# A change to a kernel

A Trainium2 kernel in raw Bass. Each change is traced through the code before it is run; then its result is given, and at the end why.

## The inputs

From the reference program:

~~~python
kernel_name = 'mk_conv_preact_d2_conv_nchw64_6a3e99'
_drawn_inputs = setup_inputs
def setup_inputs(seed: int = 0):
    np.random.seed(seed)
    _w = jnp.asarray
    def _rec_inputs():
        import jax
        import jax.numpy as jnp
        _gk = jax.random.key(seed)
        x = -0.000125 + 0.9999 * jax.random.normal(jax.random.fold_in(_gk, 1), (32, 64, 128, 128), jnp.float32)
        return x
    x = _rec_inputs()
    def _L0_conv_setup():
        import jax, jax.numpy as jnp
        import numpy as np
        from jax import lax
        B, CIN, H, W = (32, 64, 128, 128)
        COUT, K = (64, 3)
        STRIDE, PADDING = (1, 1)
        def _ste_binarize(v):
            clipped = jnp.clip(v, -1.0, 1.0)
            return lax.stop_gradient(jnp.sign(v) - clipped) + clipped
        key = jax.random.key(seed)
        kx, kw = jax.random.split(key)
        x = jax.random.normal(kx, (B, CIN, H, W), dtype=jnp.float32)
        weight = jax.random.uniform(kw, (COUT, CIN, K, K), dtype=jnp.float32) * 0.001
        return {'x': x, 'weight': weight}
    _L0_conv_all = _L0_conv_setup()
    _L0_conv_in = {k: v for k, v in _L0_conv_all.items() if k in ('weight', )}
    del _L0_conv_all
    def _L1_conv_setup():
        import jax, jax.numpy as jnp
        import numpy as np
        key = jax.random.key(seed)
        k0, k1, k2, k3 = jax.random.split(key, 4)
        B, dim, H, W = (8, 64, 256, 256)
        hidden = int(dim * 2.0)
        c2 = hidden * 2
        ps = 8
        x = jax.random.normal(k0, (B, dim, H, W), jnp.float32)
        w_in = jax.random.normal(k1, (c2, dim), jnp.float32) * 0.05
        w_dw = jax.random.normal(k2, (c2, 1, 3, 3), jnp.float32) * 0.05
        fft_params = jnp.ones((c2, 1, 1, ps, ps // 2 + 1), jnp.float32)
        w_out = jax.random.normal(k3, (dim, hidden), jnp.float32) * 0.05
        return {'x': x, 'w_in': w_in, 'w_dw': w_dw, 'fft_params': fft_params, 'w_out': w_out}
    _L1_conv_all = _L1_conv_setup()
    _L1_conv_in = {k: v for k, v in _L1_conv_all.items() if k in ('w_in', 'w_dw', 'fft_params', 'w_out', )}
    del _L1_conv_all
    return {
        "x": x,
        "L0_conv_weight": _L0_conv_in["weight"],
        "L1_conv_w_in": _L1_conv_in["w_in"],
        "L1_conv_w_dw": _L1_conv_in["w_dw"],
        "L1_conv_fft_params": _L1_conv_in["fft_params"],
        "L1_conv_w_out": _L1_conv_in["w_out"],
    }
def setup_inputs(seed=0):
    import zlib
    import numpy as np
    out = dict(_drawn_inputs(seed))
    spreads = {'L1_conv_fft_params': (1.0, 0.6)}
    factors = {'L1_conv_w_in': 8.0, 'L1_conv_w_dw': 8.0, 'L1_conv_w_out': 8.0}
    for name, (base, spread) in spreads.items():
        noise = np.random.default_rng([zlib.crc32(name.encode()), seed]).standard_normal(out[name].shape)
        drawn = base * np.exp(spread * noise) if base else spread * noise
        out[name] = jnp.asarray(drawn.astype(out[name].dtype))
    for name, factor in factors.items():
        out[name] = (out[name] * factor).astype(out[name].dtype)
    return out
~~~

## The kernel

This version passes the check below. Parts that the changes do not touch are left out, as marked.

~~~python
from contextlib import ExitStack
import concourse.bass as bass
from concourse import mybir
F32 = mybir.dt.float32
BF16 = mybir.dt.bfloat16
ALU = mybir.AluOpType
ACT = mybir.ActivationFunctionType
B, C, H, W = 32, 64, 128, 128
HID = 128
PS = 8
STRIPS = H // PS
STEPS = STRIPS // 2
# ... lines 13 to 33 stand in the diff
        out.append(("mean", b + 1, 0))
    if j == SPREAD_SLOT:
        out.append(("spread", b + 1, 0))
    return [w for w in out if 0 <= w[1] < B]
def bank_uses():
    number, n = {}, 0
    for b in range(-1, B + 1):
# ... lines 41 to 50 stand in the diff
    return number
USES = bank_uses()
USES_PER_IMAGE = USES[2, 0, "P0"] - USES[1, 0, "P0"]
class Image:
    def __init__(self, v, like):
        self.v, self.like = v, like
    def count(self, per_image, more, d=0):
        return self.v * per_image + (per_image * d + more)
    def use(self, j, name):
        b, j = (self.like, j) if j >= 0 else (self.like - 1, j + STRIPS)
        return (self.v - self.like) * USES_PER_IMAGE + USES[b, j, name]
    def strip(self, j):
        return self.v * STRIPS + j
    def has(self, j):
        return 0 <= self.like * STRIPS + j < B * STRIPS
def reached(value):
    return max(value, 0) if isinstance(value, int) else value
def over_images(eng, slot, before=None):
    for j in range(STRIPS):
        slot(Image(-1, -1), j)
    if before:
        before()
    for j in range(STRIPS):
        slot(Image(0, 0), j)
    with eng.Fori(0, (B - 4) // 2) as i:
        for parity in (1, 2):
            for j in range(STRIPS):
                slot(Image(i * 2 + parity, parity), j)
    for b in range(B - 3, B):
        for j in range(STRIPS):
            slot(Image(b, b), j)
    for j in range(4):
        slot(Image(B, B), j)
def preact_layers(nc, x, w0, w_in, w_dw, fft, w_out, square, pick, out):
    ctx = ExitStack()
    with ctx:
        def sb(name, shape, dt=F32):
            return ctx.enter_context(nc.sbuf_tensor(name, shape, dt))
        def sem(name):
            return ctx.enter_context(nc.semaphore(name))
        X = [sb(f"X{i}", [128, H // 2, W]) for i in range(2)]
        spectra = sb("spectra", [128, STEPS, TILES, 128])
        signs = sb("signs", [128, H // 2 + 2, W + 2], BF16)
        copied_h = sb("copied_h", [128, 2, 2, 2 * HID])
# ... lines 95 to 103 stand in the diff
        diagonals = sb("diagonals", [128, 2, max(PE_TAPS), 128])
        w_in_sb = sb("w_in_sb", [128, 2 * HID])
        w_dw_sb = sb("w_dw_sb", [128, 2, TAPS])
        w_out_sb = sb("w_out_sb", [128, C])
        w_conv = sb("w_conv", [128, TAPS, 128], BF16)
        moments = sb("moments", [128, 2 * STEPS, 6])
        mean_var = sb("mean_var", [128, 2])
        neg_mean = sb("neg_mean", [128, 1])
        stat = sb("stat", [128, 8])
        power = sb("power", [128, 1])
        rstd = sb("rstd", [128, 1])
        w0_sb = X[1][:, 0:5, :].rearrange("p a b -> p (a b)")[:, 0:TAPS * C].rearrange("p (t c) -> p t c", t=TAPS)
        fft_sb = X[1][0:5 * PS, 8:10, :].rearrange("p a b -> p (a b)")
        pick_sb = X[1][0:5 * PS, 10, :]
        sums = [ctx.enter_context(nc.psum_tensor(f"sums{c}", [128, PS, W], F32)) for c in range(2)]
        mixed_h = [ctx.enter_context(nc.psum_tensor(f"mixed_h{i}", [128, 2, 256], F32)) for i in range(2)]
        fresh = ctx.enter_context(nc.psum_tensor("fresh", [128, 4, W], F32))
        side = ctx.enter_context(nc.psum_tensor("side", [128, 512], F32))
        weights_in = sem("weights_in")
        cleared = sem("cleared")
        signs_cleared = sem("signs_cleared")
        tables_raw = sem("tables_raw")
        tables = sem("tables")
        diagonals_done = sem("diagonals_done")
        conv_signs = sem("conv_signs")
        x_in = [sem(f"x_in{k}") for k in range(STEPS)]
# ... lines 130 to 135 stand in the diff
        signed = sem("signed")
        with_eps = sem("with_eps")
        rstd_done = sem("rstd_done")
        step_normed = sem("step_normed")
        mixed = sem("mixed")
        copied = sem("copied")
        framed = sem("framed")
        fresh_full = sem("fresh_full")
        kept = sem("kept")
        haloed = sem("haloed")
# ... lines 146 to 151 stand in the diff
            return {k: (a - img.like, part) for k, a, part in side_work(img.like, j)}
        def taps_done(img, j, c, n=None):
            ops = [2 * (TAPS - p) for p in PE_TAPS]
            n = ops[c] if n is None else n
# ... lines 156 to 162 stand in the diff
                             (w_dw_sb[:, :, :], w_dw.rearrange("(c p) t -> p c t", p=HID))):
                sp.dma_start(dst, src).then_inc(weights_in, 16)
            for h in range(2):
                sp.dma_start(w0_sb[64 * h:64 * h + 64], w0).then_inc(weights_in, 16)
                sp.dma_start(w_in_sb[64 * h:64 * h + 64, :], w_in).then_inc(weights_in, 16)
            def image_of(dram, img, d):
                first = 1 if img.like + d > 0 else 0
                part = dram[first:B][bass.ds(img.v + (d - first), 1)]
                return part.rearrange("a c (h r) w -> (a h) c (r w)", h=2)
            def load(img, d, k):
                sp.wait_ge(stored[k], reached(img.count(32, 0, d - 1)))
                for h in range(2):
                    src = image_of(x, img, d)
                    sp.dma_start(X[(img.like + d) % 2][64 * h:64 * h + 64, PS * k:PS * k + PS, :]
                                 .rearrange("p r w -> p (r w)"),
                                 src[h, :, k * CHUNK:(k + 1) * CHUNK]).then_inc(x_in[k], 16)
            for k in range(STEPS):
                load(Image(-1, -1), 1, k)
            def slot(img, j):
                if j >= LOAD_FROM and img.like + 2 < B:
                    if img.like == -1 and j == LOAD_FROM:
                        sp.wait_ge(tables_raw, 1)
                        sp.wait_ge(conv_signs, 2)
                        sp.wait_ge(own, 1)
                    load(img, 2, j - LOAD_FROM)
                if img.like >= 0 and j < STEPS - (STRIPS - LOAD_FROM) and img.like + 1 < B:
                    load(img, 1, j + STRIPS - LOAD_FROM)
                if img.has(j - 4):
# ... lines 191 to 197 stand in the diff
                                 .rearrange("p r w -> p (r w)")).then_inc(stored[k], 16)
            over_images(sp, slot)
            for k in range(STEPS):
                sp.wait_ge(stored[k], 32 * B)
        @block.gpsimd
        def _(pool):
            nc.gpsimd.memset(signs[:], 0.0).then_inc(signs_cleared, 1)
            nc.gpsimd.memset(power[:], -0.5).then_inc(signs_cleared, 1)
            nc.gpsimd.memset(zeros[:], 0.0).then_inc(signs_cleared, 1)
            def frame(img, j, u):
                m = img.count(4 * STRIPS, 4 * j + u)
                pool.wait_ge(copied, reached(m + 1))
                if u % 2 == 0:
                    pool.wait_ge(fresh_full, reached(img.count(4 * STRIPS, 4 * (j - 2) + 2 * (u // 2) + 2)))
                if img.like == 0 and j == 0 and u == 0:
                    pool.wait_ge(tables, 1)
                for i in range(2):
# ... lines 215 to 244 stand in the diff
        @block.scalar
        def _(act):
            act.wait_ge(weights_in, 16 * 9)
            act.wait_ge(cleared, 2)
            for h in range(2):
                nc.scalar.activation(w_conv[64 * h:64 * h + 64, :, 64 * h:64 * h + 64], w0_sb[64 * h:64 * h + 64],
                                     ACT.Sign).then_inc(conv_signs, 1)
            def keep(use, dst):
                act.wait_ge(side_full, reached(use))
                nc.scalar.copy(dst, side[:, :].rearrange("p (t f) -> p t f", t=4)).then_inc(side_free, 1)
            def keep_pixels(img, j, q, c):
# ... lines 256 to 290 stand in the diff
                        Xa = X[(img.like + d) % 2]
                        act.wait_ge(centred, reached(img.count(1, 1, d)))
                        if img.like == -1:
                            act.wait_ge(signs_cleared, 3)
                        sign_part(img, d, 0)
                        nc.scalar.activation(signs[64:128, 0, 1:W + 1], Xa[0:64, H // 2 - 1, :], ACT.Sign,
                                             bias=neg_mean[0:64, 0:1]).then_inc(signed, 1)
                        nc.scalar.activation(signs[0:64, H // 2 + 1, 1:W + 1], Xa[64:128, 0, :], ACT.Sign,
# ... lines 299 to 310 stand in the diff
                if q == 0:
                    pe.wait_ge(side_free, reached(step_use(Image(img.v + 1, img.like + 1) if after else img, j % STRIPS)))
                for u in (2 * q, 2 * q + 1):
                    pe.wait_ge(copied, reached(img.count(4 * STRIPS, 4 * j + u - 1)))
                    for i in range(2):
                        last = nc.tensor.matmul(mixed_h[u % 2][:, i, :], spectra[64 * h:64 * h + 64, k, 2 * u + i, :],
                                                w_in_sb[64 * h:64 * h + 64, :], start=True, stop=True)
                    last.then_inc(mixed, 1)
            def pixels(img, j, q, c):
                pe.wait_ge(framed, reached(img.count(4 * STRIPS, 4 * j + 2 * q + 2)))
                pe.wait_ge(kept, reached(img.count(4 * STRIPS, 4 * j + 2 * q + c)))
                for t in range(4):
                    last = nc.tensor.matmul(fresh[:, t, :], filtered[:, j % 2, 4 * q + t, HID * c:HID * c + HID],
# ... lines 324 to 334 stand in the diff
                                                plane[:, j % RING, c, 4 * q + n // 3:4 * q + n // 3 + 4, n % 3:n % 3 + W],
                                                start=(n == 0), stop=(n == PE_TAPS[c] - 1))
                last.then_inc(started, 1)
            def side_bank(use):
                pe.wait_ge(side_free, reached(use - 1))
            def project(img, j, q):
                s = (j - 4) % STRIPS
                h = s // STEPS
                side_bank(img.use(j, f"P{q}"))
                pe.wait_ge(gated, reached(img.strip(j - 3)))
                nc.tensor.matmul(side[64 * h:64 * h + 64, :], w_out_sb[:, :], gate[:, (j - 4) % 2, 512 * q:512 * q + 512],
                                 start=True, stop=True).then_inc(side_full, 1)
            def turn(img, j, d, k, i):
                side_bank(img.use(j, f"T{i}"))
                if i == 0:
                    pe.wait_ge(step_normed, reached(img.count(STEPS, k + 1, d)))
                for t in range(4):
                    last = nc.tensor.transpose(side[:, 128 * t:128 * t + 128], normed[:, 4 * i + t, :], ident)
                last.then_inc(side_full, 1)
            def spectrum(img, j, i):
                side_bank(img.use(j, f"D{i}"))
                pe.wait_ge(side_free, reached(img.use(j, f"T{i}")))
                for t in range(4):
                    last = nc.tensor.matmul(side[:, 128 * t:128 * t + 128], turned[:, 4 * i + t, :], to_spectrum,
                                            start=True, stop=True)
                last.then_inc(side_full, 1)
            def conv(img, j, d, k, i):
                side_bank(img.use(j, f"C{i}"))
                pe.wait_ge(signed, reached(img.count(STEPS + 2, min(k + 1, STEPS - 1) + 3, d)))
                row = PS * k + 4 * i
                for tap in range(TAPS):
                    dy, dx = tap // 3, tap % 3
                    last = nc.tensor.matmul(side[:, :], w_conv[:, tap, :], signs[:, row + dy:row + dy + 4, dx:dx + W],
                                            start=(tap == 0), stop=(tap == TAPS - 1))
                last.then_inc(side_full, 1)
            def group_mean(img, j, name, col, which, d):
                side_bank(img.use(j, name))
                pe.wait_ge(own_moments, reached(img.count(3, which, d)))
# ... lines 373 to 382 stand in the diff
                    turn(img, j, *parts["step"], 0)
                if "conv" in parts:
# ... lines 385 to 417 stand in the diff
            nc.vector.memset(plane[:], 0.0).then_inc(cleared, 1)
            dve.wait_ge(weights_in, 16 * 9)
            for c in range(2):
                for n in range(PE_TAPS[c]):
                    nc.vector.tensor_scalar(diagonals[:, c, n, :], ident, w_dw_sb[:, c, n:n + 1], None,
                                            ALU.mult).then_inc(diagonals_done, 1)
            dve.wait_ge(tables_raw, 1)
            nc.vector.tensor_copy(gains[:, :], side[:, 0:256]).then_inc(tables, 1)
            def chunk_moments(Xa, k, i):
                return nc.vector.bn_stats(moments[:, 2 * k + i, :],
# ... lines 428 to 451 stand in the diff
                nc.vector.tensor_tensor(stat[:, 1:2], side[:, 0:1], mean_var[:, 0:1], ALU.subtract).then_inc(side_free, 1)
# ... lines 453 to 458 stand in the diff
                nc.vector.tensor_copy(stat[:, 5:6], side[:, 0:1]).then_inc(side_free, 1)
            def normalise(img, j, d, k):
                dve.wait_ge(rstd_done, reached(img.count(1, 1, d)))
                dve.wait_ge(own, reached(img.count(3, 3, d)))
                if k > 0:
                    dve.wait_ge(side_full, reached(img.use(j - 1, "T1")))
                elif img.like + d > 0:
# ... lines 466 to 483 stand in the diff
                    rows = sums[c][:, 4 * q:4 * q + 4, :]
                    nc.vector.scalar_tensor_tensor(
# ... lines 486 to 525 stand in the diff
    import numpy as np
    y, x = np.meshgrid(np.arange(PS), np.arange(PS), indexing="ij")
    basis, pick = [], []
    for v in range(PS // 2 + 1):
        for u in range(PS):
            paired = v in (0, PS // 2)
            if paired and u > PS // 2:
                continue
            angle = 2 * np.pi * (u * y + v * x) / PS
            own = np.zeros((PS, PS // 2 + 1))
            if paired:
                own[u, v] += 0.5
                own[-u % PS, v] += 0.5
            else:
                own[u, v] = 1
            if paired and u in (0, PS // 2):
# ... lines 542 to 579 left out
~~~

## The check

Each version is built for the chip and then run in the instruction-level simulator with its race detector on. The run must end, and the outputs must be finite and agree with the reference within bounds. A version can fail by a data race, a semaphore race, a deadlock, NaN or inf, wrong values, a read of memory that it has not written, or a refusal by the build. The simulator fills memory that was never written with NaN and refuses most reads of bytes that still belong to an earlier tile. The race detector takes semaphore waits and drains, with what follows from them, as order. Queue order serves between TensorE's matmuls and transposes, except in the row-tile case below; on another engine it does not order a compute instruction's write after an earlier compute instruction's read, whatever the distance. It also counts as data races, when nothing orders them, two engines on one PSUM bank and 32-partition quadrant, reads included; two matmuls from different row tiles of one tiling mode into one bank and quadrant; and two Pool instructions in which different Q7 cores both read or both write the same 16 partitions, the cores being counted from each operand's start partition. A wait on an engine's compute instruction covers its earlier compute instructions. Most reads of SBUF or PSUM bytes last written under another tensor's name are refused, padding included.

## Change 1, to the kernel above

~~~diff
--- before.py
+++ after.py
@@ -13,21 +13,25 @@
 CHUNK = PS * W
 TILES = PS
 TAPS = 9
-PE_TAPS = (3, 2)
+PE_TAPS = (2, 2)
 RING = 4
 EPS = 1e-5
-STAT_FROM, CONV_FROM, STEP_FROM, LOAD_FROM = 14, 6, 14, 13
-MEAN_SLOT, SPREAD_SLOT = 5, 13
+STAT_FROM, CONV_FROM, STEP_FROM, LOAD_FROM = 14, 6, 15, 13
+MEAN_SLOT, SPREAD_SLOT = 5, 14
 def side_work(b, j):
     out = []
     if j >= STEP_FROM:
         out.append(("step", b + 1, j - STEP_FROM))
+    if j < STEP_FROM - STEPS:
+        out.append(("step", b, j + STRIPS - STEP_FROM))
+    if j >= STAT_FROM:
         out.append(("stat", b + 2, j - STAT_FROM))
-    if j < STEP_FROM - STEPS:
-        out.append(("step", b, j + 16 - STEP_FROM))
-        out.append(("stat", b + 1, j + 16 - STAT_FROM))
+    if j < STAT_FROM - STEPS:
+        out.append(("stat", b + 1, j + STRIPS - STAT_FROM))
     if CONV_FROM <= j < CONV_FROM + STEPS:
         out.append(("conv", b + 1, j - CONV_FROM))
+    if CONV_FROM <= j - 1 < CONV_FROM + STEPS:
+        out.append(("late", b + 1, j - 1 - CONV_FROM))
     if CONV_FROM <= j + 1 < CONV_FROM + STEPS:
         out.append(("sign", b + 1, j + 1 - CONV_FROM))
     if j == MEAN_SLOT:
@@ -41,10 +45,10 @@
         for j in range(STRIPS):
             kinds = [k for k, _, _ in side_work(b, j)]
             project = 4 <= b * STRIPS + j < B * STRIPS + 4
-            for name, there in (("P0", project), ("T0", "step" in kinds), ("C0", "conv" in kinds),
-                                ("T1", "step" in kinds), ("P1", project), ("D0", "step" in kinds),
-                                ("C1", "conv" in kinds), ("D1", "step" in kinds), ("M", "mean" in kinds),
-                                ("S0", "spread" in kinds), ("S1", "spread" in kinds)):
+            for name, there in (("T0", "step" in kinds), ("C0", "conv" in kinds), ("T1", "step" in kinds),
+                                ("P0", project), ("M", "mean" in kinds), ("S0", "spread" in kinds),
+                                ("S1", "spread" in kinds), ("D0", "step" in kinds), ("P1", project),
+                                ("D1", "step" in kinds), ("C1", "conv" in kinds)):
                 if there:
                     n += 1
                     number[b, j, name] = n
@@ -95,9 +99,12 @@
         filtered = sb("filtered", [128, 2, TILES, 2 * HID])
         plane = sb("plane", [128, RING, 2, PS + 2, W + 2])
         gate = sb("gate", [128, 2, CHUNK])
+        second = sb("second", [128, CHUNK])
+        from_side = sb("from_side", [128, 512])
+        projected = sb("projected", [128, 512])
         normed = sb("normed", [128, TILES, 128])
         turned = sb("turned", [128, TILES, 128])
-        zeros = sb("zeros", [128, 2, W])
+        zeros = sb("zeros", [128, 1, 1])
         sq = sb("sq", [128, 4, 128])
         ident, average, to_spectrum, to_pixels = (sq[:, i, :] for i in range(4))
         gains = sb("gains", [128, 2 * HID])
@@ -130,6 +137,8 @@
         stored = [sem(f"stored{k}") for k in range(STEPS)]
         side_full = sem("side_full")
         side_free = sem("side_free")
+        x1_done = sem("x1_done")
+        result_done = sem("result_done")
         own_moments = sem("own_moments")
         own = sem("own")
         centred = sem("centred")
@@ -146,6 +155,7 @@
         started = sem("started")
         tapped = sem("tapped")
         gelu_done = sem("gelu_done")
+        second_kept = sem("second_kept")
         gated = sem("gated")
         block = ctx.enter_context(nc.Block())
         def normal_parts(img, j):
@@ -156,7 +166,7 @@
             return img.count(sum(ops) * STRIPS, sum(ops) * j + (ops[0] if c else 0) + n)
         def step_use(img, j):
             k = j % STEPS
-            return img.use(k - (16 - STEP_FROM) if k >= 16 - STEP_FROM else k - 16 + STEP_FROM, "D1")
+            return img.use(k - (STRIPS - STEP_FROM), "D1")
         @block.sync
         def _(sp):
             for dst, src in ((sq[:, :, :], square), (pick_sb, pick), (fft_sb, fft), (w_out_sb[:, :], w_out),
@@ -191,7 +201,7 @@
                     s = (j - 4) % STRIPS
                     par = (img.like if j >= 4 else img.like - 1) % 2
                     h, k = s // STEPS, s % STEPS
-                    sp.wait_ge(side_free, reached(img.use(j, "P1")))
+                    sp.wait_ge(result_done, reached(img.count(2 * STRIPS, 2 * (j - 4) + 2)))
                     dst = image_of(out, img, 0 if j >= 4 else -1)
                     sp.dma_start(dst[h, :, k * CHUNK:(k + 1) * CHUNK],
                                  X[par][64 * h:64 * h + 64, PS * k:PS * k + PS, :]
@@ -215,30 +225,71 @@
                     last = nc.gpsimd.tensor_tensor(filtered[:, j % 2, 2 * u + i, :], copied_h[:, u % 2, i, :],
                                                    gains[:, :], ALU.mult)
                 last.then_inc(framed, 1)
-            def halo(img, j):
-                s, ring = j % STRIPS, j % RING
+            def put(dst, row):
+                return nc.gpsimd.tensor_tensor(dst, row, zeros[:, :, :].to_broadcast([128, 2, W]), ALU.subtract)
+            def halo_above(img, j):
+                pool.wait_ge(kept, reached(img.count(4 * STRIPS, 4 * j + 2)))
+                if j % STRIPS:
+                    put(plane[:, (j - 1) % RING, :, PS + 1, 1:W + 1], plane[:, j % RING, :, 1, 1:W + 1]).then_inc(haloed, 1)
+                else:
+                    put(plane[:, j % RING, :, 0, 1:W + 1], zeros[:, :, :].to_broadcast([128, 2, W])).then_inc(haloed, 1)
+            def halo_below(img, j):
                 pool.wait_ge(kept, reached(img.count(4 * STRIPS, 4 * j + 4)))
                 pool.wait_ge(tapped, reached(taps_done(img, j - 3, 1)))
-                def put(dst, row):
-                    return nc.gpsimd.tensor_tensor(dst, row, zeros[:, :, :], ALU.subtract)
-                if s > 0:
-                    put(plane[:, (ring - 1) % RING, :, PS + 1, 1:W + 1], plane[:, ring, :, 1, 1:W + 1])
-                if s == STRIPS - 1:
-                    put(plane[:, ring, :, PS + 1, 1:W + 1], zeros[:, :, :])
-                last_row = plane[:, ring, :, PS, 1:W + 1] if s < STRIPS - 1 else zeros[:, :, :]
-                put(plane[:, (ring + 1) % RING, :, 0, 1:W + 1], last_row).then_inc(haloed, 1)
+                if j % STRIPS < STRIPS - 1:
+                    put(plane[:, (j + 1) % RING, :, 0, 1:W + 1], plane[:, j % RING, :, PS, 1:W + 1]).then_inc(haloed, 1)
+                else:
+                    put(plane[:, j % RING, :, PS + 1, 1:W + 1],
+                        zeros[:, :, :].to_broadcast([128, 2, W])).then_inc(haloed, 1)
+            def gate_part(img, j):
+                pool.wait_ge(gelu_done, reached(img.strip(j + 1)))
+                pool.wait_ge(second_kept, reached(img.strip(j + 1)))
+                g = gate[:, j % 2, :]
+                nc.gpsimd.tensor_tensor(g, second[:, :], g, ALU.mult).then_inc(gated, 1)
+            def residual(img, j, q, conv):
+                s = (j - 4) % STRIPS
+                par = (img.like if j >= 4 else img.like - 1) % 2
+                h, k = s // STEPS, s % STEPS
+                pool.wait_ge(gated, reached(img.strip(j - 3)))
+                if img.has(j - 1):
+                    pool.wait_ge(haloed, reached(img.count(2 * STRIPS, 2 * (j - 1) + 1)))
+                if img.has(j):
+                    pool.wait_ge(framed, reached(img.count(4 * STRIPS, 4 * j + 2 * q + 2)))
+                if conv:
+                    pool.wait_ge(x1_done, reached(img.count(2 * STEPS, 2 * conv[1] + 1, conv[0])))
+                pool.wait_ge(side_free, reached(img.use(j, f"P{q}")))
+                px = X[par][64 * h:64 * h + 64, PS * k + 4 * q:PS * k + 4 * q + 4, :].rearrange("p y x -> p (y x)")
+                nc.gpsimd.tensor_tensor(px, projected[64 * h:64 * h + 64, :], px, ALU.add).then_inc(result_done, 1)
+                pool.wait_ge(result_done, reached(img.count(2 * STRIPS, 2 * (j - 4) + q + 1)))
+            def conv_part(img, j, d, k, i):
+                pool.wait_ge(side_free, reached(img.use(j, f"C{i}")))
+                rows = X[(img.like + d) % 2][:, PS * k + 4 * i:PS * k + 4 * i + 4, :].rearrange("p r w -> p (r w)")
+                nc.gpsimd.tensor_tensor(rows, from_side[:, :], rows, ALU.add).then_inc(x1_done, 1)
             def slot(img, j):
+                parts = normal_parts(img, j)
+                if img.has(j - 4):
+                    gate_part(img, j - 4)
                 if img.has(j):
                     frame(img, j, 0)
+                if img.has(j - 1):
+                    halo_above(img, j - 1)
+                if img.has(j):
                     frame(img, j, 1)
+                if "conv" in parts:
+                    conv_part(img, j, *parts["conv"], 0)
+                if img.has(j - 4):
+                    residual(img, j, 0, parts.get("conv"))
                 if img.has(j):
                     frame(img, j, 2)
                     frame(img, j, 3)
-                if img.has(j - 1):
-                    halo(img, j - 1)
-                if "spread" in normal_parts(img, j):
-                    d, _ = normal_parts(img, j)["spread"]
-                    pool.wait_ge(with_eps, reached(img.count(1, 1, d)))
+                if img.has(j - 4):
+                    residual(img, j, 1, parts.get("conv"))
+                if "conv" in parts:
+                    conv_part(img, j, *parts["conv"], 1)
+                if img.has(j - 1):
+                    halo_below(img, j - 1)
+                if "spread" in parts:
+                    pool.wait_ge(with_eps, reached(img.count(1, 1, parts["spread"][0])))
                     nc.gpsimd.tensor_tensor(rstd[:], stat[:, 3:4], power[:], ALU.pow).then_inc(rstd_done, 1)
             pool.wait_ge(signs_cleared, 3)
             over_images(pool, slot)
@@ -256,35 +307,59 @@
                 act.wait_ge(fresh_full, reached(img.count(4 * STRIPS, 4 * j + 2 * q + c + 1)))
                 act.wait_ge(tapped, reached(taps_done(img, j - RING, 1)))
                 nc.scalar.copy(plane[:, j % RING, c, 1 + 4 * q:5 + 4 * q, 1:W + 1], fresh[:, :, :]).then_inc(kept, 1)
+            def keep_conv(img, j, d, k, i):
+                act.wait_ge(side_full, reached(img.use(j, f"C{i}")))
+                act.wait_ge(x1_done, reached(img.count(2 * STEPS, 2 * k + i, d)))
+                nc.scalar.copy(from_side[:, :], side[:, :]).then_inc(side_free, 1)
+            def keep_projection(img, j, q):
+                h = ((j - 4) % STRIPS) // STEPS
+                act.wait_ge(side_full, reached(img.use(j, f"P{q}")))
+                act.wait_ge(result_done, reached(img.count(2 * STRIPS, 2 * (j - 4) + q)))
+                nc.scalar.copy(projected[64 * h:64 * h + 64, :], side[64 * h:64 * h + 64, :]).then_inc(side_free, 1)
+            def keep_second(img, j):
+                act.wait_ge(tapped, reached(taps_done(img, j, 1)))
+                act.wait_ge(gated, reached(img.strip(j)))
+                nc.scalar.copy(second[:, :], sums[1][:, :, :].rearrange("p y x -> p (y x)")).then_inc(second_kept, 1)
+            def copy_mixed(img, j, u):
+                m = img.count(4 * STRIPS, 4 * j + u)
+                act.wait_ge(mixed, reached(m + 1))
+                act.wait_ge(framed, reached(m - 1))
+                nc.scalar.copy(copied_h[:, u % 2], mixed_h[u % 2][:, :, :]).then_inc(copied, 1)
+            def gelu(img, j):
+                act.wait_ge(tapped, reached(taps_done(img, j, 0)))
+                if img.has(j - 2):
+                    act.wait_ge(side_full, reached(img.use(j + 2, "P1")))
+                nc.scalar.activation(gate[:, j % 2, :], sums[0][:, :, :].rearrange("p y x -> p (y x)"),
+                                     ACT.Gelu).then_inc(gelu_done, 1)
             def sign_part(img, d, k):
                 Xa = X[(img.like + d) % 2]
                 nc.scalar.activation(signs[:, 1 + PS * k:1 + PS * k + PS, 1:W + 1], Xa[:, PS * k:PS * k + PS, :],
                                      ACT.Sign, bias=neg_mean[:, 0:1]).then_inc(signed, 1)
             def slot(img, j):
                 parts = normal_parts(img, j)
-                for q in range(2):
-                    if img.has(j - 1):
-                        keep_pixels(img, j - 1, q, 0)
-                        keep_pixels(img, j - 1, q, 1)
-                    if img.has(j):
-                        for u in (2 * q, 2 * q + 1):
-                            m = img.count(4 * STRIPS, 4 * j + u)
-                            act.wait_ge(mixed, reached(m + 1))
-                            act.wait_ge(framed, reached(m - 1))
-                            nc.scalar.copy(copied_h[:, u % 2], mixed_h[u % 2][:, :, :]).then_inc(copied, 1)
-                    if q == 0 and img.has(j - 3):
-                        act.wait_ge(tapped, reached(taps_done(img, j - 3, 0)))
-                        if img.has(j - 5):
-                            act.wait_ge(side_full, reached(img.use(j - 1, "P1")))
-                        nc.scalar.activation(gate[:, (j - 3) % 2, :], sums[0][:, :, :].rearrange("p y x -> p (y x)"),
-                                             ACT.Gelu).then_inc(gelu_done, 1)
-                    if "step" in parts:
-                        d, k = parts["step"]
-                        for i in range(2):
-                            if q == 0:
-                                keep(img.use(j, f"T{i}"), turned[:, 4 * i:4 * i + 4, :])
-                            else:
-                                keep(img.use(j, f"D{i}"), spectra[:, k, 4 * i:4 * i + 4, :])
+                step = parts.get("step")
+                if img.has(j - 4):
+                    keep_second(img, j - 4)
+                if img.has(j):
+                    copy_mixed(img, j, 0)
+                    copy_mixed(img, j, 1)
+                if img.has(j - 1):
+                    keep_pixels(img, j - 1, 0, 0)
+                if step:
+                    keep(img.use(j, "T0"), turned[:, 0:4, :])
+                if "conv" in parts:
+                    keep_conv(img, j, *parts["conv"], 0)
+                if img.has(j - 1):
+                    keep_pixels(img, j - 1, 0, 1)
+                if step:
+                    keep(img.use(j, "T1"), turned[:, 4:8, :])
+                if img.has(j - 3):
+                    gelu(img, j - 3)
+                if img.has(j - 4):
+                    keep_projection(img, j, 0)
+                if img.has(j):
+                    copy_mixed(img, j, 2)
+                    copy_mixed(img, j, 3)
                 if "sign" in parts:
                     d, k = parts["sign"]
                     if k == 0:
@@ -299,12 +374,25 @@
                                              bias=neg_mean[64:128, 0:1]).then_inc(signed, 1)
                     if k + 1 < STEPS:
                         sign_part(img, d, k + 1)
+                if step:
+                    keep(img.use(j, "D0"), spectra[:, step[1], 0:4, :])
+                if img.has(j - 1):
+                    keep_pixels(img, j - 1, 1, 0)
+                if img.has(j - 4):
+                    keep_projection(img, j, 1)
+                if img.has(j - 1):
+                    keep_pixels(img, j - 1, 1, 1)
+                if step:
+                    keep(img.use(j, "D1"), spectra[:, step[1], 4:8, :])
+                if "conv" in parts:
+                    keep_conv(img, j, *parts["conv"], 1)
             over_images(act, slot)
         @block.tensor
         def _(pe):
             pe.wait_ge(weights_in, 16 * 9)
             nc.tensor.matmul(side[:, 0:256], pick_sb, fft_sb, start=True, stop=True).then_inc(tables_raw, 1)
             pe.wait_ge(conv_signs, 2)
+            pe.wait_ge(tables, 1)
             def mix(img, j, q):
                 h, k = (j % STRIPS) // STEPS, j % STEPS
                 after = j >= STRIPS
@@ -324,11 +412,11 @@
                                             to_pixels, start=True, stop=True)
                 last.then_inc(fresh_full, 1)
             def start_taps(img, j, c):
-                pe.wait_ge(haloed, reached(img.strip(j) + (1 if j % STRIPS == STRIPS - 1 else 2)))
+                pe.wait_ge(haloed, reached(img.count(2 * STRIPS, 2 * j + (2 if j % STRIPS == STRIPS - 1 else 3))))
                 if c == 0:
                     pe.wait_ge(gelu_done, reached(img.strip(j)))
                 else:
-                    pe.wait_ge(gated, reached(img.strip(j)))
+                    pe.wait_ge(second_kept, reached(img.strip(j)))
                 for q in range(2):
                     for n in range(PE_TAPS[c]):
                         last = nc.tensor.matmul(sums[c][:, 4 * q:4 * q + 4, :], diagonals[:, c, n, :],
@@ -373,10 +461,6 @@
                 nc.tensor.matmul(side[:, 0:1], average, col, start=True, stop=True).then_inc(side_full, 1)
             def slot(img, j):
                 parts = normal_parts(img, j)
-                if img.has(j - 3):
-                    start_taps(img, j - 3, 1)
-                if img.has(j - 4):
-                    project(img, j, 0)
                 if img.has(j - 1):
                     pixels(img, j - 1, 0, 0)
                 if "step" in parts:
@@ -385,33 +469,40 @@
                     conv(img, j, *parts["conv"], 0)
                 if img.has(j - 1):
                     pixels(img, j - 1, 0, 1)
+                if "step" in parts:
+                    turn(img, j, *parts["step"], 1)
+                if img.has(j - 3):
+                    start_taps(img, j - 3, 1)
+                if img.has(j - 4):
+                    project(img, j, 0)
                 if img.has(j):
                     mix(img, j, 1)
-                if "step" in parts:
-                    turn(img, j, *parts["step"], 1)
-                if img.has(j - 1):
-                    pixels(img, j - 1, 1, 0)
-                if img.has(j - 4):
-                    project(img, j, 1)
-                if "step" in parts:
-                    spectrum(img, j, 0)
-                if "conv" in parts:
-                    conv(img, j, *parts["conv"], 1)
-                if img.has(j - 1):
-                    pixels(img, j - 1, 1, 1)
-                if img.has(j + 1) and img.like >= 0:
-                    mix(img, j + 1, 0)
-                if "step" in parts:
-                    spectrum(img, j, 1)
-                if img.has(j - 2):
-                    start_taps(img, j - 2, 0)
                 if "mean" in parts:
                     group_mean(img, j, "M", mean_var[:, 0:1], 1, parts["mean"][0])
                 if "spread" in parts:
-                    d = parts["spread"][0]
-                    group_mean(img, j, "S0", mean_var[:, 0:1], 2, d)
-                    group_mean(img, j, "S1", stat[:, 2:3], 3, d)
-            over_images(pe, slot, before=lambda: (pe.wait_ge(tables, 1), pe.wait_ge(diagonals_done, sum(PE_TAPS)), mix(Image(0, 0), 0, 0)))
+                    group_mean(img, j, "S0", mean_var[:, 0:1], 2, parts["spread"][0])
+                if img.has(j - 2):
+                    start_taps(img, j - 2, 0)
+                if "spread" in parts:
+                    group_mean(img, j, "S1", stat[:, 2:3], 3, parts["spread"][0])
+                if "step" in parts:
+                    spectrum(img, j, 0)
+                if img.has(j - 1):
+                    pixels(img, j - 1, 1, 0)
+                if img.has(j - 4):
+                    project(img, j, 1)
+                if img.has(j - 1):
+                    pixels(img, j - 1, 1, 1)
+                if "step" in parts:
+                    spectrum(img, j, 1)
+                if "conv" in parts:
+                    conv(img, j, *parts["conv"], 1)
+                if img.has(j + 1) and img.like >= 0:
+                    mix(img, j + 1, 0)
+            def before():
+                pe.wait_ge(diagonals_done, sum(PE_TAPS))
+                mix(Image(0, 0), 0, 0)
+            over_images(pe, slot, before)
         @block.vector
         def _(dve):
             nc.vector.memset(w_conv[:], 0.0).then_inc(cleared, 1)
@@ -428,24 +519,24 @@
                                           Xa[:, PS * k + 4 * i:PS * k + 4 * i + 4, :].rearrange("p r w -> p (r w)"))
             def stat_part(img, d, k):
                 dve.wait_ge(x_in[k], reached(img.count(32, 32, d)))
+                if k == 0:
+                    dve.wait_ge(own_moments, reached(img.count(3, 2, d - 1)))
                 for i in range(2):
                     last = chunk_moments(X[(img.like + d) % 2], k, i)
                 if k == STEPS - 1:
                     last.then_inc(own, 1)
             def aggregate_after_wait():
                 nc.vector.memset(stat[:, 6:7], 0.0)
+            def aggregate(img, j, d, which):
+                dve.wait_ge(own, reached(img.count(3, which, d)))
+                nc.vector.memset(stat[:, 6:7], 0.0)
+                nc.vector.bn_aggr(mean_var[:, :], moments[:, :, :].rearrange("p n s -> p (n s)")).then_inc(own_moments, 1)
             def mean_part(img, j, d):
-                dve.wait_ge(own, reached(img.count(3, 1, d)))
-                aggregate_after_wait()
-                nc.vector.bn_aggr(mean_var[:, :], moments[:, :, :].rearrange("p n s -> p (n s)")).then_inc(own_moments, 1)
                 dve.wait_ge(side_full, reached(img.use(j, "M")))
                 nc.vector.tensor_scalar(neg_mean[:, :], side[:, 0:1], -1.0, None, ALU.mult).then_inc(centred, 1)
                 dve.wait_ge(centred, reached(img.count(1, 1, d)))
                 nc.vector.tensor_copy(stat[:, 4:5], side[:, 0:1]).then_inc(side_free, 1)
             def spread_part(img, j, d):
-                dve.wait_ge(own, reached(img.count(3, 2, d)))
-                aggregate_after_wait()
-                nc.vector.bn_aggr(mean_var[:, :], moments[:, :, :].rearrange("p n s -> p (n s)")).then_inc(own_moments, 1)
                 dve.wait_ge(side_full, reached(img.use(j, "S0")))
                 dve.wait_ge(own_moments, reached(img.count(3, 2, d)))
                 nc.vector.tensor_copy(stat[:, 0:1], side[:, 0:1]).then_inc(own, 1)
@@ -453,6 +544,7 @@
                 dve.wait_ge(side_free, reached(img.use(j, "S0")))
                 nc.vector.scalar_tensor_tensor(out=stat[:, 2:3], in0=stat[:, 1:2], scalar=stat[:, 1:2],
                                                in1=mean_var[:, 1:2], op0=ALU.mult, op1=ALU.add).then_inc(own_moments, 1)
+            def variance_part(img, j, d):
                 dve.wait_ge(side_full, reached(img.use(j, "S1")))
                 nc.vector.tensor_scalar(stat[:, 3:4], side[:, 0:1], EPS, None, ALU.add).then_inc(with_eps, 1)
                 dve.wait_ge(with_eps, reached(img.count(1, 1, d)))
@@ -466,18 +558,15 @@
                     dve.wait_ge(side_full, reached(img.use(j - (STRIPS - STEPS) - 1, "T1")))
                 nc.vector.tensor_scalar(normed[:, :, :], X[(img.like + d) % 2][:, PS * k:PS * k + PS, :],
                                         stat[:, 0:1], rstd[:, 0:1], ALU.subtract, ALU.mult).then_inc(step_normed, 1)
-            def conv_part(img, j, d, k, i):
-                dve.wait_ge(side_full, reached(img.use(j, f"C{i}")))
-                rows = X[(img.like + d) % 2][:, PS * k + 4 * i:PS * k + 4 * i + 4, :].rearrange("p r w -> p (r w)")
-                nc.vector.tensor_tensor(rows, side[:, :], rows, ALU.add).then_inc(side_free, 1)
-            def conv_moments(img, j, d, k, i):
-                dve.wait_ge(side_free, reached(img.use(j, f"C{i}")))
+            def conv_moments(img, d, k, i):
+                dve.wait_ge(x1_done, reached(img.count(2 * STEPS, 2 * k + i + 1, d)))
                 last = chunk_moments(X[(img.like + d) % 2], k, i)
                 if (k, i) == (STEPS - 1, 1):
                     last.then_inc(own, 1)
-            def add_taps(img, j, c):
-                dve.wait_ge(started, reached(img.count(2 * STRIPS, 2 * j + c + 1)))
-                for n in range(2 * (TAPS - PE_TAPS[c])):
+            def add_taps(img, j, c, first, last):
+                if first == 0:
+                    dve.wait_ge(started, reached(img.count(2 * STRIPS, 2 * j + c + 1)))
+                for n in range(first, last):
                     tap, q = PE_TAPS[c] + n // 2, n % 2
                     if n >= 2:
                         dve.wait_ge(tapped, reached(taps_done(img, j, c, n - 1)))
@@ -486,40 +575,35 @@
                         out=rows,
                         in0=plane[:, j % RING, c, 4 * q + tap // 3:4 * q + tap // 3 + 4, tap % 3:tap % 3 + W],
                         scalar=w_dw_sb[:, c, tap:tap + 1], in1=rows, op0=ALU.mult, op1=ALU.add).then_inc(tapped, 1)
-            def gate_part(img, j):
-                dve.wait_ge(gelu_done, reached(img.strip(j + 1)))
-                dve.wait_ge(tapped, reached(taps_done(img, j, 1)))
-                g = gate[:, j % 2, :]
-                nc.vector.tensor_tensor(g, sums[1][:, :, :].rearrange("p y x -> p (y x)"), g, ALU.mult).then_inc(gated, 1)
-            def residual(img, j, q):
-                s = (j - 4) % STRIPS
-                par = (img.like if j >= 4 else img.like - 1) % 2
-                h, k = s // STEPS, s % STEPS
-                dve.wait_ge(side_full, reached(img.use(j, f"P{q}")))
-                px = X[par][64 * h:64 * h + 64, PS * k + 4 * q:PS * k + 4 * q + 4, :]
-                nc.vector.tensor_tensor(px, side[64 * h:64 * h + 64, :].rearrange("p (y x) -> p y x", y=4), px,
-                                        ALU.add).then_inc(side_free, 1)
             def slot(img, j):
                 parts = normal_parts(img, j)
+                def taps(c, half):
+                    n = TAPS - PE_TAPS[c]
+                    if img.has(j - 3):
+                        add_taps(img, j - 3, c, n * half, n * (half + 1))
                 if "step" in parts:
                     normalise(img, j, *parts["step"])
-                for q in range(2):
-                    if img.has(j - 3):
-                        add_taps(img, j - 3, q)
-                    if img.has(j - 4):
-                        residual(img, j, q)
-                    if q == 1 and img.has(j - 3):
-                        gate_part(img, j - 3)
-                    if "conv" in parts:
-                        conv_part(img, j, *parts["conv"], q)
-                        conv_moments(img, j, *parts["conv"], q)
+                taps(0, 0)
+                if "late" in parts:
+                    conv_moments(img, *parts["late"], 1)
+                if "spread" in parts:
+                    aggregate(img, j, parts["spread"][0], 2)
                 if "stat" in parts:
                     stat_part(img, *parts["stat"])
+                if "mean" in parts:
+                    aggregate(img, j, parts["mean"][0], 1)
+                taps(0, 1)
                 if "mean" in parts:
                     mean_part(img, j, parts["mean"][0])
                 if "spread" in parts:
                     spread_part(img, j, parts["spread"][0])
-            for k in range(16 - STAT_FROM):
+                taps(1, 0)
+                if "conv" in parts:
+                    conv_moments(img, *parts["conv"], 0)
+                if "spread" in parts:
+                    variance_part(img, j, parts["spread"][0])
+                taps(1, 1)
+            for k in range(STRIPS - STAT_FROM):
                 stat_part(Image(-1, -1), 1, k)
             over_images(dve, slot)
 def fourier_constants():
~~~

### Trace

1. Hunks in order.
- `PE_TAPS` becomes (2, 2), steps start at slot 15, spread moves to 14, and a "late" item appears.
- `bank_uses` gets a new order for the `side` bank.
- New buffers `second`, `from_side` and `projected`; `zeros` shrinks to [128,1,1]. New semaphores `x1_done`, `result_done` and `second_kept`.
- `step_use` is simplified, and stores wait on `result_done`.
- Pool takes over gate, residual and conv addition, and the halo splits in two.
- ACT evacuates `side` and `sums[1]`, in a new order.
- PE is reordered, with `tables` waited early.
- DVE loses the residual, gate and conv additions, and its taps run in halves.

2. Space, in bytes per partition:
- X 65536, spectra 32768, signs 17160, copied_h 4096, filtered 16384, plane 41600, gate 8192.
- second, from_side and projected 8192; normed and turned 8192; sq 2048; gains 1024.
- diagonals 2·2·128·4 = 2048, w_in 1024, w_dw 72, w_out 256, w_conv 2304, moments 384, small ones about 56.

The sum is 211336. The Trainium skill's SBUF page gives about 208 KiB = 212992 usable. About 1.6 KB stays free, and padding of the small tensors to 32 bytes costs a few hundred. PSUM is unchanged at 2+2+1+1+1+1 = 8 banks.

3. Does the `side` order agree across engines? `bank_uses`: T0, C0, T1, P0, M, S0, S1, D0, P1, D1, C1. PE issues turn 0, conv 0, turn 1, project 0, mean, S0, S1, spectrum 0, project 1, spectrum 1, conv 1. ACT frees T0, C0, T1, P0, D0, P1, D1, C1 in that order, and DVE frees M, S0, S1. `side_bank` waits for use−1 each time, so the ACT and DVE increments of `side_free` are chained through PE. No semaphore race comes out of it.

4. Slot tables.
- Steps: slot 15 gives k=0, slots 0..6 give k=1..7.
- `step_use` for k=0 is use(−1) = slot 15 of the previous image; for k=1 it is slot 0. `mix(img, 1, 0)` is issued at the end of slot 0, after D1.
- `normalise` at k=0, j=15 waits for T1 of slot 15−8−1 = 6, the last step.
- Stats: k=0,1 at slots 14,15, k=2..7 at 0..5. The mean aggregate in slot 5 follows `stat_part` k=7.

All indices exist in USES.

5. Moments at slot 14. DVE runs late (7,1), which raises `own` to 2, then `aggregate(...,2)`, then `stat_part` k=0 of the next image, which overwrites moments. Is that write ordered after `bn_aggr`? `stat_part` waits own_moments ≥ count(3,2,d−1); with b=−1, d=2 that is 2, the increment of that very `bn_aggr`. Ordered. For the pre-loop call the value is −1, clamped to 0. Conv moments overwrite the stat moments only after `x1_done`, which follows signs, `neg_mean` and M, thus `own_moments` 1.

6. Halo counts. halo_above(s) brings 2s+1 and halo_below(s) 2s+2. Taps of strip s need the bottom row, written by halo_above(s+1) = 2s+3, or by halo_below(15) = 2s+2 on the last strip. `start_taps` waits for exactly these. The top row is halo_below(s−1), or halo_above at s%16 = 0; both are earlier. Overwriting: halo_above(s) writes ring slot s−1, last used by strip s−5; its `kept` wait follows `tapped` of s−4. halo_below(s) writes slot s+1, used by s−3, and waits `tapped` s−3. Rows read: row 1 needs q=0 of both channels (4j+2), row PS needs 4j+4. Correct.

7. Taps. 9−2 = 7 taps, 14 operations per channel; halves 0..6 and 7..13. `taps_done` uses 2·7 = 14 per channel, 28 per strip. The `started` wait occurs only in the first half, and the order c=0, then c=1 holds on both engines.

8. `sums` and the new buffers.
- `start_taps(j-3,1)` waits second_kept = strip j−3, so strip j−4 has been copied by ACT at the start of the slot.
- `sums[0]` is rewritten after `gelu_done`.
- `second` is overwritten after `gated` of strip j−5, whose reader is Pool.
- `from_side` waits `x1_done` 2k+i, and `projected` waits `result_done` 2(j−4)+q.
- `gate[(j-3)%2]` is rewritten after side_full of P1 at slot j−1, which projected strip j−5.

Each buffer is written before its first read under its own name.

9. Can Pool's new order lock? Slot j, Pool: gate(j−4), frame 0, halo_above, frame 1, conv 0, residual 0, frames 2 and 3, residual 1, conv 1, halo_below.
- ACT: second, mixed 0 and 1, pixels (0,0), T0, C0, pixels (0,1), T1, gelu, P0, mixed 2 and 3, sign, D0, pixels (1,0), P1, pixels (1,1), D1, C1.
- frame 1 needs mixed 1; ACT's mixed 3 needs frame 1, behind halo_above, which needs pixels (0,1), earlier on ACT.
- ACT P1 needs residual 0; Pool reaches that after ACT P0. Residual 1 needs P1, and frames 2 and 3 are copied before.
- PE `start_taps(j-2,0)` needs halo_above(j−1) and gelu(j−3); gelu needs DVE taps (0,*), started in the previous slot.

No cycle appears.

10. Slots 5 and 14. In slot 5 ACT's sign waits `centred`; DVE needs M; PE's M needs P0 freed, which ACT does before sign. In slot 14 S0 needs P0, then gelu, then taps (0,1); DVE reaches `spread_part` after those. `variance_part` needs S1; PE passes start_taps(12,0), already satisfiable. P1 then waits for DVE's free. Slot 15's `normalise` needs `rstd_done`, issued at the end of Pool's slot 14. Progress holds.

11. Pool core mapping. `residual` with h=1 starts at partition 64, so its cores differ from those of full-width instructions. The preceding Pool instruction is conv 0 or frame 1 for q=0 and frame 3 for q=1. It waits `gated`, `haloed` 2(j−1)+1, `framed` 4j+2q+2 and `x1_done` 2k+1. With conv present, conv 0 lies before residual 0, which that last count covers. Afterwards it waits on its own `result_done`. In the drain (img B, j=1) only gate precedes, and `gated` covers it. The previous slot's conv 1, halo_below and rstd lie before these too.

12. X accesses. conv addition of chunk k follows sign part k through `signed`, C and side_free; bn_stats waits `x1_done`. Residual of chunk k comes at slot 4 or later, and the normalise chain is finished through mix and frame. Store waits both residual halves (2(j−4)+2), and load waits `stored`. All Pool operands are in SBUF; PSUM is read by ACT and DVE only, which obeys the PSUM page's ban on GpSimd.

13. Start-up. PE waits `tables` before any further `side` write, so DVE's read of gains is safe; DVE reaches it with `weights_in` and `tables_raw` only. `zeros` is awaited through signs_cleared ≥ 3; the step-0 broadcast is an ordinary free-axis read. Whether `to_broadcast` takes this shape is a builder detail that the printed lines do not contradict.

14. Weighing: no fault was found. The riskiest new access is the 64-partition residual on Pool beside full-width Pool work, closed by `pool.wait_ge(framed, ...)`, the `x1_done` wait and the trailing `result_done` wait. The forecast is a pass, with residual doubt over an unordered pair in so large a reorder.

Verdict before the run: it passes the check (chance of passing: 77 in 100).

### Result

The version passed the check.

## Why change 1 passed

A near version failed with a data race:

~~~text
RaceCondition: Serialization hazard (Pool instruction with Q7 core 4 reading SBUF partitions 64-79 then Pool instruction with Q7 core 0 reading SBUF partitions 64-79): the earlier instruction is Pool instruction #186 and engine Pool is only synchronized with Pool instructions through #180 when the current instruction issues; two Q7 cores both reading, or both writing, the same 16 SBUF partitions at the same time can corrupt data and hang the Pool engine (seen on trn2 hardware). Make the Pool engine wait for the earlier instruction's completion before it issues the current one.
Earlier instruction:
[cut]
~~~

From that version to this one:

~~~diff
--- before.py
+++ after.py
@@ -247,11 +247,19 @@
                 g = gate[:, j % 2, :]
                 nc.gpsimd.tensor_tensor(g, second[:, :], g, ALU.mult).then_inc(gated, 1)
-            def residual(img, j, q):
+            def residual(img, j, q, conv):
                 s = (j - 4) % STRIPS
                 par = (img.like if j >= 4 else img.like - 1) % 2
                 h, k = s // STEPS, s % STEPS
+                pool.wait_ge(gated, reached(img.strip(j - 3)))
+                if img.has(j - 1):
+                    pool.wait_ge(haloed, reached(img.count(2 * STRIPS, 2 * (j - 1) + 1)))
+                if img.has(j):
+                    pool.wait_ge(framed, reached(img.count(4 * STRIPS, 4 * j + 2 * q + 2)))
+                if conv:
+                    pool.wait_ge(x1_done, reached(img.count(2 * STEPS, 2 * conv[1] + 1, conv[0])))
                 pool.wait_ge(side_free, reached(img.use(j, f"P{q}")))
                 px = X[par][64 * h:64 * h + 64, PS * k + 4 * q:PS * k + 4 * q + 4, :].rearrange("p y x -> p (y x)")
                 nc.gpsimd.tensor_tensor(px, projected[64 * h:64 * h + 64, :], px, ALU.add).then_inc(result_done, 1)
+                pool.wait_ge(result_done, reached(img.count(2 * STRIPS, 2 * (j - 4) + q + 1)))
             def conv_part(img, j, d, k, i):
                 pool.wait_ge(side_free, reached(img.use(j, f"C{i}")))
@@ -271,10 +279,10 @@
                     conv_part(img, j, *parts["conv"], 0)
                 if img.has(j - 4):
-                    residual(img, j, 0)
+                    residual(img, j, 0, parts.get("conv"))
                 if img.has(j):
                     frame(img, j, 2)
                     frame(img, j, 3)
                 if img.has(j - 4):
-                    residual(img, j, 1)
+                    residual(img, j, 1, parts.get("conv"))
                 if "conv" in parts:
                     conv_part(img, j, *parts["conv"], 1)
~~~

The change moves the residual to Pool as `nc.gpsimd.tensor_tensor(px, projected[64 * h:64 * h + 64, :], px, ALU.add)`. Pool's Q7 cores are counted from the operand's start partition. For h = 1 core 0 therefore serves partitions 64-79, which core 4 serves in every full-width Pool instruction (gate, frame, halo, conv addition). Two cores reading or writing the same 16 partitions at once is a hazard, real on trn2, and Pool queue order does not prevent it.

Inside `residual` the near version had only the `side_free` wait. Its message shows that pair: core 4 reading 64-79 in instruction #186, then core 0, with Pool synchronized only through #180. The message as printed does not name the later instruction, but the residual with h = 1 is the only Pool instruction in the printed code whose operands start at partition 64.

The passing version waits on the Pool work ahead: `gated`, `haloed` to 2(j−1)+1, `framed` to 4j+2q+2, and `x1_done` to 2k+1. In a slot with all parts, residual 0 directly follows conv addition 0, which the `x1_done` wait covers; without conv it follows frame 1, which `framed` 4j+2 covers. Residual 1 follows frame 3, covered by `framed` 4j+4. The trailing `result_done` wait holds back the next full-width instruction until the residual has finished.

The trace in hindsight. The forecast was right. Step 11 decided it: it names the shifted cores and finds the wait for each preceding Pool instruction, and step 14 names this as the riskiest access. Step 5 rests partly on the chain from `own_moments` through M, `centred`, `signed` and C to `x1_done`, whose waits are all printed, and step 13 leaves the `to_broadcast` shape to the builder; the pass settles that the build accepts it and that the detector finds no unordered pair in these orders. Step 2's sum of 211336 recounts correctly.

To carry over. When Pool work on operands starting at partition 64 is mixed with full-width Pool instructions, check that a semaphore wait or an explicit drain covers the Pool instructions before it and another holds back those after it.
